# First-pair id broadcast moved from DMA to TensorE, last pair's grams moved ahead of the MLP, evacuation copies reordered

A Trainium2 kernel in raw Bass, reviewed for correctness before it was run.

## The reference

~~~python
import numpy as np
import jax
import jax.numpy as jnp
def _softmax(x, axis=-1):
    return jax.nn.softmax(x, axis=axis)
def _gelu(x):
    return jax.nn.gelu(x, approximate=True)
def _silu(x):
    return jax.nn.silu(x)
def _sigmoid(x):
    return jax.nn.sigmoid(x)
def _layernorm(x, axis=-1, eps=1e-05):
    m = jnp.mean(x, axis=axis, keepdims=True)
    v = jnp.var(x, axis=axis, keepdims=True)
    return (x - m) / jnp.sqrt(v + eps)
def _scatter_add(tgt, idx, src, axis=0):
    return tgt.at[idx].add(src)
def _segment_sum(src, seg, n):
    return jax.ops.segment_sum(src, seg, n)
kernel_name = 'mk_dlrm_tower_d1_rec_r8_f699b3'
def setup_inputs(seed: int=0):
    np.random.seed(seed)
    _w = jnp.asarray
    def _rec_inputs():
        import jax
        import jax.numpy as jnp
        _tk = jax.random.key(seed)
        dense_ctx = jax.random.normal(jax.random.fold_in(_tk, 190), (2048, 16), jnp.float32)
        ids = jnp.stack([jax.random.randint(jax.random.fold_in(_tk, 200 + f), (2048,), 0, v, jnp.int32) for f, v in enumerate([125000, 12500, 12500, 1000, 12500, 1000, 12500, 1000, 1000, 12500, 1250, 1000, 12500, 1000, 1000, 1000, 1250, 12500, 1250, 12500, 12500, 1250, 1000, 1000, 1000, 1000, 1000])], axis=1)
        tbl_0 = 0.05 * jax.random.normal(jax.random.fold_in(_tk, 500 + 0), (125000, 128), jnp.float32)
        tbl_1 = 0.05 * jax.random.normal(jax.random.fold_in(_tk, 500 + 1), (12500, 128), jnp.float32)
        tbl_2 = 0.05 * jax.random.normal(jax.random.fold_in(_tk, 500 + 2), (12500, 128), jnp.float32)
        tbl_3 = 0.05 * jax.random.normal(jax.random.fold_in(_tk, 500 + 3), (1000, 128), jnp.float32)
        tbl_4 = 0.05 * jax.random.normal(jax.random.fold_in(_tk, 500 + 4), (12500, 128), jnp.float32)
        tbl_5 = 0.05 * jax.random.normal(jax.random.fold_in(_tk, 500 + 5), (1000, 128), jnp.float32)
        tbl_6 = 0.05 * jax.random.normal(jax.random.fold_in(_tk, 500 + 6), (12500, 128), jnp.float32)
        tbl_7 = 0.05 * jax.random.normal(jax.random.fold_in(_tk, 500 + 7), (1000, 128), jnp.float32)
        tbl_8 = 0.05 * jax.random.normal(jax.random.fold_in(_tk, 500 + 8), (1000, 128), jnp.float32)
        tbl_9 = 0.05 * jax.random.normal(jax.random.fold_in(_tk, 500 + 9), (12500, 128), jnp.float32)
        tbl_10 = 0.05 * jax.random.normal(jax.random.fold_in(_tk, 500 + 10), (1250, 128), jnp.float32)
        tbl_11 = 0.05 * jax.random.normal(jax.random.fold_in(_tk, 500 + 11), (1000, 128), jnp.float32)
        tbl_12 = 0.05 * jax.random.normal(jax.random.fold_in(_tk, 500 + 12), (12500, 128), jnp.float32)
        tbl_13 = 0.05 * jax.random.normal(jax.random.fold_in(_tk, 500 + 13), (1000, 128), jnp.float32)
        tbl_14 = 0.05 * jax.random.normal(jax.random.fold_in(_tk, 500 + 14), (1000, 128), jnp.float32)
        tbl_15 = 0.05 * jax.random.normal(jax.random.fold_in(_tk, 500 + 15), (1000, 128), jnp.float32)
        tbl_16 = 0.05 * jax.random.normal(jax.random.fold_in(_tk, 500 + 16), (1250, 128), jnp.float32)
        tbl_17 = 0.05 * jax.random.normal(jax.random.fold_in(_tk, 500 + 17), (12500, 128), jnp.float32)
        tbl_18 = 0.05 * jax.random.normal(jax.random.fold_in(_tk, 500 + 18), (1250, 128), jnp.float32)
        tbl_19 = 0.05 * jax.random.normal(jax.random.fold_in(_tk, 500 + 19), (12500, 128), jnp.float32)
        tbl_20 = 0.05 * jax.random.normal(jax.random.fold_in(_tk, 500 + 20), (12500, 128), jnp.float32)
        tbl_21 = 0.05 * jax.random.normal(jax.random.fold_in(_tk, 500 + 21), (1250, 128), jnp.float32)
        tbl_22 = 0.05 * jax.random.normal(jax.random.fold_in(_tk, 500 + 22), (1000, 128), jnp.float32)
        tbl_23 = 0.05 * jax.random.normal(jax.random.fold_in(_tk, 500 + 23), (1000, 128), jnp.float32)
        tbl_24 = 0.05 * jax.random.normal(jax.random.fold_in(_tk, 500 + 24), (1000, 128), jnp.float32)
        tbl_25 = 0.05 * jax.random.normal(jax.random.fold_in(_tk, 500 + 25), (1000, 128), jnp.float32)
        tbl_26 = 0.05 * jax.random.normal(jax.random.fold_in(_tk, 500 + 26), (1000, 128), jnp.float32)
        _rk = jax.random.fold_in(_tk, 7)
        W_top1 = 0.0521996 * jax.random.normal(jax.random.fold_in(_tk, 801), (367, 512), jnp.float32)
        W_top2 = 0.0441942 * jax.random.normal(jax.random.fold_in(_tk, 802), (512, 256), jnp.float32)
        W_top3 = 0.0625 * jax.random.normal(jax.random.fold_in(_tk, 803), (256, 1), jnp.float32)
        b_top1 = jnp.zeros((512,), jnp.float32)
        b_top2 = jnp.zeros((256,), jnp.float32)
        return (dense_ctx, ids, tbl_0, tbl_1, tbl_2, tbl_3, tbl_4, tbl_5, tbl_6, tbl_7, tbl_8, tbl_9, tbl_10, tbl_11, tbl_12, tbl_13, tbl_14, tbl_15, tbl_16, tbl_17, tbl_18, tbl_19, tbl_20, tbl_21, tbl_22, tbl_23, tbl_24, tbl_25, tbl_26, W_top1, b_top1, W_top2, b_top2, W_top3)
    dense_ctx, ids, tbl_0, tbl_1, tbl_2, tbl_3, tbl_4, tbl_5, tbl_6, tbl_7, tbl_8, tbl_9, tbl_10, tbl_11, tbl_12, tbl_13, tbl_14, tbl_15, tbl_16, tbl_17, tbl_18, tbl_19, tbl_20, tbl_21, tbl_22, tbl_23, tbl_24, tbl_25, tbl_26, W_top1, b_top1, W_top2, b_top2, W_top3 = _rec_inputs()
    def _L0_rec_setup():
        import jax, jax.numpy as jnp
        import numpy as np
        NUM_FEATURES = 27
        EMBED_DIM = 128
        BATCH = 4096
        key = jax.random.key(seed)
        inputs = jax.random.normal(key, (BATCH, NUM_FEATURES, EMBED_DIM), dtype=jnp.float32)
        return {'inputs': inputs}
    _L0_rec_all = _L0_rec_setup()
    _L0_rec_in = {k: v for k, v in _L0_rec_all.items() if k in ()}
    del _L0_rec_all
    return {'dense_ctx': dense_ctx, 'ids': ids, 'tbl_0': tbl_0, 'tbl_1': tbl_1, 'tbl_2': tbl_2, 'tbl_3': tbl_3, 'tbl_4': tbl_4, 'tbl_5': tbl_5, 'tbl_6': tbl_6, 'tbl_7': tbl_7, 'tbl_8': tbl_8, 'tbl_9': tbl_9, 'tbl_10': tbl_10, 'tbl_11': tbl_11, 'tbl_12': tbl_12, 'tbl_13': tbl_13, 'tbl_14': tbl_14, 'tbl_15': tbl_15, 'tbl_16': tbl_16, 'tbl_17': tbl_17, 'tbl_18': tbl_18, 'tbl_19': tbl_19, 'tbl_20': tbl_20, 'tbl_21': tbl_21, 'tbl_22': tbl_22, 'tbl_23': tbl_23, 'tbl_24': tbl_24, 'tbl_25': tbl_25, 'tbl_26': tbl_26, 'W_top1': W_top1, 'b_top1': b_top1, 'W_top2': W_top2, 'b_top2': b_top2, 'W_top3': W_top3}
def reference(dense_ctx, ids, tbl_0, tbl_1, tbl_2, tbl_3, tbl_4, tbl_5, tbl_6, tbl_7, tbl_8, tbl_9, tbl_10, tbl_11, tbl_12, tbl_13, tbl_14, tbl_15, tbl_16, tbl_17, tbl_18, tbl_19, tbl_20, tbl_21, tbl_22, tbl_23, tbl_24, tbl_25, tbl_26, W_top1, b_top1, W_top2, b_top2, W_top3):
    import jax
    import jax.numpy as jnp
    def _L0_rec_ref(inputs):
        import jax, jax.numpy as jnp
        import numpy as np
        NUM_FEATURES = 27
        EMBED_DIM = 128
        BATCH = 4096
        interactions = jnp.einsum('bnd,bmd->bnm', inputs, inputs)
        n = inputs.shape[1]
        i, j = jnp.triu_indices(n, k=1)
        return interactions[:, i, j]
    e = jnp.stack([tbl_0[ids[:, 0]], tbl_1[ids[:, 1]], tbl_2[ids[:, 2]], tbl_3[ids[:, 3]], tbl_4[ids[:, 4]], tbl_5[ids[:, 5]], tbl_6[ids[:, 6]], tbl_7[ids[:, 7]], tbl_8[ids[:, 8]], tbl_9[ids[:, 9]], tbl_10[ids[:, 10]], tbl_11[ids[:, 11]], tbl_12[ids[:, 12]], tbl_13[ids[:, 13]], tbl_14[ids[:, 14]], tbl_15[ids[:, 15]], tbl_16[ids[:, 16]], tbl_17[ids[:, 17]], tbl_18[ids[:, 18]], tbl_19[ids[:, 19]], tbl_20[ids[:, 20]], tbl_21[ids[:, 21]], tbl_22[ids[:, 22]], tbl_23[ids[:, 23]], tbl_24[ids[:, 24]], tbl_25[ids[:, 25]], tbl_26[ids[:, 26]]], axis=1)
    z = _L0_rec_ref(e)
    z = z.reshape(z.shape[0], -1)
    h = jnp.concatenate([z, dense_ctx], axis=1)
    h = jnp.maximum(h @ W_top1 + b_top1, 0.0)
    h = jnp.maximum(h @ W_top2 + b_top2, 0.0)
    y = h @ W_top3
    return y
_drawn_inputs = setup_inputs
def setup_inputs(seed=0):
    import zlib
    import numpy as np
    out = dict(_drawn_inputs(seed))
    spreads = {'b_top1': (0.0, 0.1), 'b_top2': (0.0, 0.1)}
    factors = {}
    for name, (base, spread) in spreads.items():
        noise = np.random.default_rng([zlib.crc32(name.encode()), seed]).standard_normal(out[name].shape)
        drawn = base * np.exp(spread * noise) if base else spread * noise
        out[name] = jnp.asarray(drawn.astype(out[name].dtype))
    for name, factor in factors.items():
        out[name] = (out[name] * factor).astype(out[name].dtype)
    return out
~~~

## The kernel before

This version passed the check below.

~~~python
from contextlib import ExitStack
import numpy as np
import concourse.bass as bass
from concourse import mybir
F32 = mybir.dt.float32
F32R = mybir.dt.float32r
I32 = mybir.dt.int32
ALU = mybir.AluOpType
ACT = mybir.ActivationFunctionType
P = 128
BATCH = 2048
NF = 27
DIM = 128
DENSE = 16
HID1, HID2 = 512, 256
M1, M2 = HID1 // P, HID2 // P
TILES = 2
PAIR = TILES * P
PAIRS = BATCH // PAIR
VOCAB_ONEHOT = 1000
ROWS = 125
ROWS_PER = VOCAB_ONEHOT // ROWS
ONEHOT = [3, 5, 7, 8, 11, 13, 14, 15, 22, 23]
GATHERED = [f for f in range(NF) if f not in ONEHOT]
NG, NO = len(GATHERED), len(ONEHOT)
SLOT_FEATURE = GATHERED + ONEHOT
ONEHOT_RING = 3
IDS_HALVES = ((0, NO // 2), (NO // 2, NO))
EMB_BANKS = 3
LOOKUPS_A_BANK = 2
TURNS_A_BANK = 4
LOOKUP_BANKS = -(-NO // LOOKUPS_A_BANK)
TURN_BANKS = -(-NG // TURNS_A_BANK)
PAIR_BANKS = LOOKUP_BANKS + TILES * TURN_BANKS
FIRST_LOOKUP_BANKS = 3
HALVES, ABREAST = 2, 2
QUARTERS = HALVES * ABREAST
GROUPS = P // QUARTERS
GRAM_COLS = ABREAST * NF
HALF_ROWS = P // HALVES
GRAM_PART = HALF_ROWS + GRAM_COLS
GROUPS_A_BANK = 8
GRAM_BANKS = 2
TILE_GRAMS = GROUPS // GROUPS_A_BANK
PAIR_GRAMS = TILES * TILE_GRAMS
RUN = TILES * GROUPS
SHIFTS = 14
FIRSTS = NF - 1
STEP_FIRSTS = (9, 9, 8)
STEPS = len(STEP_FIRSTS)
DENSE_PART = 96
MLP_CHUNKS = M1 + M2 + 1
STAGES = 4
NQ = P
QUAD = 1
DENSE_COLUMN = (STEPS - 1) * P + DENSE_PART
def product_place(first, shift):
    step = min(first // STEP_FIRSTS[0], STEPS - 1)
    place = (shift - 1) * STEP_FIRSTS[step] + first - step * STEP_FIRSTS[0]
    if step == STEPS - 1 and place >= DENSE_PART:
        place += DENSE
    return step, place
def folded_pairs():
    seen, out = set(), []
    for first in range(FIRSTS):
        for shift in range(1, SHIFTS + 1):
            row, other = divmod(first * NF + first + shift, NF)
            pair = frozenset((row, other))
            if pair in seen:
                continue
            seen.add(pair)
            step, place = product_place(first, shift)
            slot = row if place >= row else row - NF
            out.append((step * P + place - slot, slot, other))
    assert len(out) == NF * (NF - 1) // 2
    return out
def build(nc, dense_t, ids_rows, ids_onehot, gathered_tables, onehot_tables, w1, w2, w3, b1, b2, out):
    with ExitStack() as ctx:
        def sb(name, shape, dt=F32):
            return ctx.enter_context(nc.sbuf_tensor(name, shape, dt))
        def sem(name):
            return ctx.enter_context(nc.semaphore(name))
        def bank(name):
            return ctx.enter_context(nc.psum_tensor(name, [P, 512], F32))
        idx = sb("idx", [P, PAIRS, TILES * NG], I32)
        ids_b = sb("ids_b", [P, NO, PAIR], I32)
        rows = sb("rows", [P, TILES, NG, DIM])
        emb = sb("emb", [P, TILES, P, NF])
        gram = sb("gram", [P, ABREAST, NF, RUN])
        z = sb("z", [P, STEPS, PAIR])
        table_hi = sb("table_hi", [P, NO, ROWS_PER, DIM], F32R)
        table_lo = sb("table_lo", [P, NO, ROWS_PER, DIM], F32R)
        onehot = sb("onehot", [P, ONEHOT_RING, ROWS_PER, PAIR], F32R)
        row_id_i = sb("row_id_i", [P, ROWS_PER], I32)
        ident = sb("ident", [P, P])
        w1_sb = sb("w1_sb", [P, STEPS, HID1])
        w2_sb = sb("w2_sb", [P, M1, HID2])
        w3_sb = sb("w3_sb", [P, M2])
        b1_sb = sb("b1_sb", [P, M1])
        b2_sb = sb("b2_sb", [P, M2])
        dense = sb("dense", [P, BATCH])
        h1 = sb("h1", [P, M1, PAIR])
        h2 = sb("h2", [P, M2, PAIR])
        y = sb("y", [1, 2, PAIR])
        products = nc.dram_tensor("products", (2, NF, NF, QUARTERS, RUN), F32)
        part = ROWS_PER * DIM
        gram_flat = gram[:, :, :, :].rearrange("p s j g -> p (s j g)")
        stages = [gram_flat[0:ROWS, k * part:(k + 1) * part] for k in range(STAGES - 1)]
        stages.append(h1[0:ROWS, :, :].rearrange("p m b -> p (m b)"))
        emb_ps = [bank(f"emb_ps{i}") for i in range(EMB_BANKS)]
        gram_ps = [bank(f"gram_ps{i}") for i in range(GRAM_BANKS)]
        mlp_ps = [bank(f"mlp_ps{i}") for i in range(2)]
        row_id = bank("row_id")
        idx_loaded = [sem(f"idx_loaded{i}") for i in range(2)]
        ids_first = [sem(f"ids_first{i}") for i in range(NO)]
        ids_loaded = [sem(f"ids_loaded{i}") for i in range(len(IDS_HALVES))]
        table_loaded = [sem(f"table_loaded{i}") for i in range(NO)]
        weights_loaded = sem("weights_loaded")
        dense_loaded = sem("dense_loaded")
        dense_placed = sem("dense_placed")
        gathered = [[sem(f"gathered{t}_{i}") for i in range(TURN_BANKS)] for t in range(TILES)]
        ident_steps = sem("ident_steps")
        table_rounded = sem("table_rounded")
        table_split = sem("table_split")
        cleared = sem("cleared")
        onehot_ready = sem("onehot_ready")
        looked_up = sem("looked_up")
        turned = sem("turned")
        emb_taken = sem("emb_taken")
        gram_full = sem("gram_full")
        gram_taken = sem("gram_taken")
        products_out = sem("products_out")
        z_loaded = sem("z_loaded")
        mlp_full = sem("mlp_full")
        mlp_taken = sem("mlp_taken")
        y_stored = [sem(f"y_stored{i}") for i in range(2)]
        Z_LOADS = STEPS + 1
        TABLE_PARTS = ((0, 120), (120, ROWS))
        def turn_bank(n):
            return n * TURNS_A_BANK, min(TURNS_A_BANK, NG - n * TURNS_A_BANK)
        def turns_before(p, t, n=0):
            return (p * TILES + t) * TURN_BANKS + n
        def lookups_by(p, n):
            return p * NO + min((n + 1) * LOOKUPS_A_BANK, NO)
        def emb_bank(p, n):
            return p * PAIR_BANKS + n
        def lookup_bank(p, n):
            return n + TURN_BANKS if p == 0 and n >= FIRST_LOOKUP_BANKS else n
        def tile_bank(p, t, n):
            return (FIRST_LOOKUP_BANKS if p == 0 and t == 0 else LOOKUP_BANKS + t * TURN_BANKS) + n
        def tile_end(t):
            return LOOKUP_BANKS + (t + 1) * TURN_BANKS
        block = ctx.enter_context(nc.Block())
        @block.sync
        def _(sp):
            def load_ids(p, half):
                k0, k1 = IDS_HALVES[half]
                sp.dma_start(ids_b[:, k0:k1, :],
                             ids_onehot[k0:k1, p * PAIR:(p + 1) * PAIR].partition_broadcast(P)
                             ).then_inc(ids_loaded[half], 16)
            def load_table(n):
                if n >= STAGES:
                    sp.wait_ge(table_split, n - STAGES + 1)
                table = onehot_tables[n].rearrange("(p j) d -> p (j d)", j=ROWS_PER)
                for p0, p1 in TABLE_PARTS:
                    sp.dma_start(stages[n % STAGES][p0:p1, :], table[p0:p1, :]).then_inc(table_loaded[n], 16)
            def store_products(p):
                sp.wait_ge(gram_taken, (p + 1) * PAIR_GRAMS)
                for q in range(QUARTERS):
                    half, s = divmod(q, ABREAST)
                    row = half * HALF_ROWS + s * NF
                    sp.dma_start(products[p % 2, :, :, q, :], gram[row:row + NF, s, :, :]).then_inc(products_out, 16)
            def entries(p, step, shift0, shift1):
                first = step * STEP_FIRSTS[0]
                offset = (p % 2) * NF * NF * PAIR + (first * (NF + 1) + shift0) * PAIR
                return bass.AP(products, offset, [[PAIR, shift1 - shift0], [(NF + 1) * PAIR, STEP_FIRSTS[step]],
                                                  [1, PAIR]])
            def load_z(p):
                if p > 0:
                    sp.wait_ge(mlp_full, (p - 1) * MLP_CHUNKS + M1)
                sp.wait_ge(products_out, (p + 1) * QUARTERS * 16)
                for step in range(STEPS - 1):
                    n = STEP_FIRSTS[step] * SHIFTS
                    sp.dma_start(z[0:n, step, :], entries(p, step, 1, SHIFTS + 1)).then_inc(z_loaded, 16)
                split = 1 + DENSE_PART // STEP_FIRSTS[-1]
                sp.dma_start(z[0:DENSE_PART, STEPS - 1, :], entries(p, STEPS - 1, 1, split)).then_inc(z_loaded, 16)
                sp.dma_start(z[DENSE_PART + DENSE:P, STEPS - 1, :],
                             entries(p, STEPS - 1, split, SHIFTS + 1)).then_inc(z_loaded, 16)
            def store_y(p):
                sp.wait_ge(mlp_taken, (p + 1) * MLP_CHUNKS)
                sp.dma_start(out[p * PAIR:(p + 1) * PAIR, :].rearrange("n o -> o n"), y[:, p % 2, :]
                             ).then_inc(y_stored[p % 2], 16)
            sp.dma_start(idx[:, 0, :], ids_rows[0, :, :]).then_inc(idx_loaded[0], 16)
            for n in range(NO):
                load_table(n)
                sp.dma_start(ids_b[:, n, :], ids_onehot[n, 0:PAIR].partition_broadcast(P)).then_inc(ids_first[n], 16)
            sp.dma_start(idx[:, 1:PAIRS, :], ids_rows[1:PAIRS, :, :].rearrange("a p f -> p a f")
                         ).then_inc(idx_loaded[1], 16)
            for dst, src in ((w1_sb, w1), (w2_sb, w2), (w3_sb, w3), (b1_sb, b1), (b2_sb, b2)):
                sp.dma_start(dst[:], src).then_inc(weights_loaded, 16)
            sp.dma_start(dense[DENSE_PART:DENSE_PART + DENSE, :], dense_t).then_inc(dense_loaded, 16)
            for p in range(PAIRS + 1):
                if p > 0:
                    store_products(p - 1)
                    load_z(p - 1)
                if p + 1 < PAIRS:
                    for half, (_, k1) in enumerate(IDS_HALVES):
                        sp.wait_ge(onehot_ready, p * NO + k1)
                        load_ids(p + 1, half)
                if p > 0:
                    store_y(p - 1)
            for par in range(2):
                sp.wait_ge(y_stored[par], 16 * (PAIRS // 2))
        @block.gpsimd
        def _(pool):
            nc.gpsimd.memset(ident[:], 0.0).then_inc(ident_steps, 1)
            nc.gpsimd.iota(row_id_i[:], pattern=[[1, ROWS_PER]], base=0,
                           channel_multiplier=ROWS_PER).then_inc(ident_steps, 1)
            pool.wait_ge(ident_steps, 2)
            nc.gpsimd.affine_select(out=ident[:], in_=ident[:], compare_op=ALU.not_equal, fill=1.0,
                                    base=0, pattern=[[-1, P]], channel_multiplier=1).then_inc(ident_steps, 1)
            for p in range(PAIRS):
                if p < 2:
                    pool.wait_ge(idx_loaded[p], 16)
                for t in range(TILES):
                    for n in range(TURN_BANKS):
                        if p > 0:
                            pool.wait_ge(turned, turns_before(p - 1, t, n + 1))
                        first, size = turn_bank(n)
                        for f in range(first, first + size):
                            col = t * NG + f
                            pool.indirect_dma_start(
                                out=rows[:, t, f, :], out_offset=None, in_=gathered_tables[f],
                                in_offset=bass.IndirectOffsetOnAxis(ap=idx[:, p, col:col + 1], axis=0),
                            ).then_inc(gathered[t][n], 16)
        @block.tensor
        def _(pe):
            def free_emb_bank(p, n):
                b = emb_bank(p, n)
                if b >= EMB_BANKS:
                    pe.wait_ge(emb_taken, b - EMB_BANKS + 1)
                return emb_ps[b % EMB_BANKS]
            def look_up(p, n):
                ps = free_emb_bank(p, lookup_bank(p, n))
                for k in range(n * LOOKUPS_A_BANK, min((n + 1) * LOOKUPS_A_BANK, NO)):
                    c0 = k % LOOKUPS_A_BANK * PAIR
                    if p == 0:
                        pe.wait_ge(table_split, k + 1)
                    pe.wait_ge(onehot_ready, p * NO + k + 1)
                    slot = (p * NO + k) % ONEHOT_RING
                    for j in range(ROWS_PER):
                        nc.tensor.matmul(ps[:, c0:c0 + PAIR], table_hi[0:ROWS, k, j, :], onehot[0:ROWS, slot, j, :],
                                         start=j == 0, stop=False)
                        last = nc.tensor.matmul(ps[:, c0:c0 + PAIR], table_lo[0:ROWS, k, j, :],
                                                onehot[0:ROWS, slot, j, :], start=False, stop=j == ROWS_PER - 1)
                    last.then_inc(looked_up, 1)
            def turn(p, t):
                for n in range(TURN_BANKS):
                    ps = free_emb_bank(p, tile_bank(p, t, n))
                    first, size = turn_bank(n)
                    pe.wait_ge(gathered[t][n], (p + 1) * 16 * size)
                    for f in range(size):
                        last = nc.tensor.transpose(ps[:, f * P:(f + 1) * P], rows[:, t, first + f, :], ident[:])
                    last.then_inc(turned, 1)
            def gram_products(p, t):
                pe.wait_ge(emb_taken, emb_bank(p, tile_end(t)))
                for i in range(TILE_GRAMS):
                    a = p * PAIR_GRAMS + t * TILE_GRAMS + i
                    if a >= GRAM_BANKS:
                        pe.wait_ge(gram_taken, a - GRAM_BANKS + 1)
                    ps = gram_ps[a % GRAM_BANKS]
                    for b in range(GROUPS_A_BANK):
                        group = i * GROUPS_A_BANK + b
                        for half in range(HALVES):
                            first = group * QUARTERS + half * ABREAST
                            samples = emb[:, t, first:first + ABREAST, :].rearrange("d s f -> d (s f)")
                            last = nc.tensor.matmul(
                                ps[half * HALF_ROWS:half * HALF_ROWS + GRAM_COLS, b * GRAM_COLS:(b + 1) * GRAM_COLS],
                                samples, samples, start=True, stop=True)
                    last.then_inc(gram_full, 1)
            def free_mlp_bank(chunk):
                if chunk >= 2:
                    pe.wait_ge(mlp_taken, chunk - 1)
                return mlp_ps[chunk % 2]
            def layer1(p):
                pe.wait_ge(dense_placed, p + 1)
                pe.wait_ge(z_loaded, (p + 1) * Z_LOADS * 16)
                for m in range(M1):
                    ps = free_mlp_bank(p * MLP_CHUNKS + m)
                    for s in range(STEPS):
                        k = P if s == STEPS - 1 else STEP_FIRSTS[s] * SHIFTS
                        last = nc.tensor.matmul(ps[:, 0:PAIR], w1_sb[0:k, s, m * P:(m + 1) * P], z[0:k, s, :],
                                                start=s == 0, stop=s == STEPS - 1)
                    last.then_inc(mlp_full, 1)
            def layer2(p):
                pe.wait_ge(mlp_taken, p * MLP_CHUNKS + M1)
                for m in range(M2):
                    ps = free_mlp_bank(p * MLP_CHUNKS + M1 + m)
                    for k in range(M1):
                        last = nc.tensor.matmul(ps[:, 0:PAIR], w2_sb[:, k, m * P:(m + 1) * P], h1[:, k, :],
                                                start=k == 0, stop=k == M1 - 1)
                    last.then_inc(mlp_full, 1)
            def layer3(p):
                pe.wait_ge(mlp_taken, p * MLP_CHUNKS + M1 + M2)
                ps = free_mlp_bank(p * MLP_CHUNKS + M1 + M2)
                for k in range(M2):
                    last = nc.tensor.matmul(ps[0:1, 0:PAIR], w3_sb[:, k:k + 1], h2[:, k, :],
                                            start=k == 0, stop=k == M2 - 1)
                last.then_inc(mlp_full, 1)
            pe.wait_ge(ident_steps, 3)
            pe.wait_ge(cleared, 1)
            for p in range(PAIRS + 1):
                if p < PAIRS:
                    for n in range(LOOKUP_BANKS):
                        if p == 0 and n == FIRST_LOOKUP_BANKS:
                            turn(p, 0)
                        look_up(p, n)
                    if p > 0:
                        turn(p, 0)
                if p > 0:
                    if p == 1:
                        pe.wait_ge(weights_loaded, 5 * 16)
                    layer1(p - 1)
                if p < PAIRS:
                    turn(p, 1)
                if p > 0:
                    layer2(p - 1)
                if p < PAIRS:
                    gram_products(p, 0)
                if p > 0:
                    layer3(p - 1)
                if p < PAIRS:
                    gram_products(p, 1)
        @block.vector
        def _(dve):
            def make_onehot(p, k):
                seq = p * NO + k
                half = 0 if k < IDS_HALVES[0][1] else 1
                if p == 0:
                    dve.wait_ge(ids_first[k], 16)
                else:
                    dve.wait_ge(ids_loaded[half], p * 16)
                if seq >= ONEHOT_RING:
                    dve.wait_ge(looked_up, seq - ONEHOT_RING + 1)
                nc.vector.tensor_tensor(
                    onehot[0:ROWS, seq % ONEHOT_RING, :, :],
                    ids_b[0:ROWS, k, :].unsqueeze(1).broadcast_to([ROWS, ROWS_PER, PAIR]),
                    row_id[0:ROWS, 0:ROWS_PER].unsqueeze(2).broadcast_to([ROWS, ROWS_PER, PAIR]),
                    ALU.is_equal).then_inc(onehot_ready, 1)
            for i in range(GRAM_BANKS):
                last = nc.vector.memset(gram_ps[i][:, :], 0.0)
            last.then_inc(cleared, 1)
            dve.wait_ge(ident_steps, 2)
            nc.vector.tensor_copy(row_id[:, 0:ROWS_PER], row_id_i[:]).then_inc(cleared, 1)
            dve.wait_ge(cleared, 2)
            for n in range(NO):
                dve.wait_ge(table_loaded[n], 16 * len(TABLE_PARTS))
                dve.wait_ge(table_rounded, n + 1)
                nc.vector.tensor_tensor(table_lo[0:ROWS, n, :, :].rearrange("p j d -> p (j d)"), stages[n % STAGES],
                                        table_hi[0:ROWS, n, :, :].rearrange("p j d -> p (j d)").bitcast(F32),
                                        ALU.subtract).then_inc(table_split, 1)
                make_onehot(0, n)
            for p in range(1, PAIRS):
                for k in range(NO):
                    make_onehot(p, k)
        @block.scalar
        def _(act):
            def round_table(n):
                act.wait_ge(table_loaded[n], 16 * len(TABLE_PARTS))
                nc.scalar.copy(table_hi[0:ROWS, n, :, :].rearrange("p j d -> p (j d)"), stages[n % STAGES]
                               ).then_inc(table_rounded, 1)
            def take_lookups(p, n):
                act.wait_ge(looked_up, lookups_by(p, n))
                k0 = n * LOOKUPS_A_BANK
                size = min(LOOKUPS_A_BANK, NO - k0)
                slot = NG + k0
                nc.scalar.copy(emb[:, :, :, slot:slot + size].rearrange("d t b f -> d f (t b)"),
                               emb_ps[emb_bank(p, lookup_bank(p, n)) % EMB_BANKS][:, 0:size * PAIR].rearrange("d (f b) -> d f b", f=size)
                               ).then_inc(emb_taken, 1)
            def take_turned(p, t):
                for n in range(TURN_BANKS):
                    act.wait_ge(turned, turns_before(p, t, n + 1))
                    first, size = turn_bank(n)
                    ps = emb_ps[emb_bank(p, tile_bank(p, t, n)) % EMB_BANKS]
                    nc.scalar.copy(emb[:, t, :, first:first + size].rearrange("d b f -> d f b"),
                                   ps[:, 0:size * P].rearrange("d (f b) -> d f b", f=size)).then_inc(emb_taken, 1)
            def take_gram(p, t):
                if t == 0 and p > 0:
                    act.wait_ge(products_out, p * QUARTERS * 16)
                for i in range(TILE_GRAMS):
                    a = p * PAIR_GRAMS + t * TILE_GRAMS + i
                    act.wait_ge(gram_full, a + 1)
                    g0 = t * GROUPS + i * GROUPS_A_BANK
                    nc.scalar.copy(
                        gram[0:GRAM_PART, :, :, g0:g0 + GROUPS_A_BANK].rearrange("r s j g -> r g (s j)"),
                        gram_ps[a % GRAM_BANKS][0:GRAM_PART, 0:GROUPS_A_BANK * GRAM_COLS].rearrange(
                            "r (g c) -> r g c", c=GRAM_COLS)).then_inc(gram_taken, 1)
            def take_layer1(p):
                for m in range(M1):
                    chunk = p * MLP_CHUNKS + m
                    act.wait_ge(mlp_full, chunk + 1)
                    nc.scalar.activation(h1[:, m, :], mlp_ps[chunk % 2][:, 0:PAIR], ACT.Relu,
                                         bias=b1_sb[:, m:m + 1]).then_inc(mlp_taken, 1)
            def take_layer2(p):
                for m in range(M2):
                    chunk = p * MLP_CHUNKS + M1 + m
                    act.wait_ge(mlp_full, chunk + 1)
                    nc.scalar.activation(h2[:, m, :], mlp_ps[chunk % 2][:, 0:PAIR], ACT.Relu,
                                         bias=b2_sb[:, m:m + 1]).then_inc(mlp_taken, 1)
            def take_layer3(p):
                chunk = p * MLP_CHUNKS + M1 + M2
                act.wait_ge(mlp_full, chunk + 1)
                if p >= 2:
                    act.wait_ge(y_stored[p % 2], p // 2 * 16)
                nc.scalar.copy(y[:, p % 2, :].rearrange("o (g q) -> o q g", q=QUARTERS),
                               mlp_ps[chunk % 2][0:1, 0:PAIR].rearrange("o (q g) -> o q g", q=QUARTERS)
                               ).then_inc(mlp_taken, 1)
            def place_dense(p):
                if p == 0:
                    act.wait_ge(dense_loaded, 16)
                nc.scalar.copy(z[DENSE_PART:DENSE_PART + DENSE, STEPS - 1, :].rearrange("d (q g) -> d q g", q=QUARTERS),
                               dense[DENSE_PART:DENSE_PART + DENSE, p * PAIR:(p + 1) * PAIR].rearrange(
                                   "d (g q) -> d q g", q=QUARTERS)).then_inc(dense_placed, 1)
            ahead = EMB_BANKS * LOOKUPS_A_BANK
            for n in range(ahead):
                round_table(n)
            for p in range(PAIRS + 1):
                if p < PAIRS:
                    for n in range(LOOKUP_BANKS):
                        if p == 0 and n == FIRST_LOOKUP_BANKS:
                            take_turned(p, 0)
                        take_lookups(p, n)
                        if p == 0:
                            for k in range(ahead + n * LOOKUPS_A_BANK, min(ahead + (n + 1) * LOOKUPS_A_BANK, NO)):
                                round_table(k)
                    if p > 0:
                        take_turned(p, 0)
                if p > 0:
                    take_layer1(p - 1)
                if p < PAIRS:
                    place_dense(p)
                    take_turned(p, 1)
                if p > 0:
                    take_layer2(p - 1)
                if p < PAIRS:
                    if p == 0:
                        act.wait_ge(table_split, NO)
                    take_gram(p, 0)
                if p > 0:
                    take_layer3(p - 1)
                if p < PAIRS:
                    take_gram(p, 1)
def layer1_layout(w):
    laid = np.zeros((STEPS, P, HID1), w.dtype)
    for c, row, other in folded_pairs():
        i, j = sorted((SLOT_FEATURE[row], SLOT_FEATURE[other]))
        n = i * NF - i * (i + 1) // 2 + (j - i - 1)
        laid[c // NQ, (c % NQ) * QUAD + row] = w[n]
    q = DENSE_COLUMN % NQ
    laid[DENSE_COLUMN // NQ, q * QUAD:q * QUAD + DENSE] = w[NF * (NF - 1) // 2:]
    return laid.transpose(1, 0, 2)
def kernel(**inputs):
    import concourse.bacc as bacc
    from concourse.bass_utils import run_bass_kernel_spmd
    a = {k: np.asarray(v) for k, v in inputs.items()}
    ids = a["ids"]
    nc = bacc.Bacc("TRN2", target_bir_lowering=False, num_devices=1)
    arrays = {}
    def dram(name, array):
        arrays[name] = np.ascontiguousarray(array)
        return nc.dram_tensor(name, arrays[name].shape, mybir.dt.from_np(arrays[name].dtype),
                              kind="ExternalInput").ap()
    out = nc.dram_tensor("out", (BATCH, 1), F32, kind="ExternalOutput").ap()
    build(
        nc,
        dram("dense_t", a["dense_ctx"].T),
        dram("ids_rows", ids[:, GATHERED].reshape(PAIRS, TILES, P, NG).transpose(0, 2, 1, 3)
             .reshape(PAIRS, P, TILES * NG)),
        dram("ids_onehot", ids[:, ONEHOT].T),
        [dram(f"tbl_{f}_rows", a[f"tbl_{f}"]) for f in GATHERED],
        [dram(f"tbl_{f}_rows", a[f"tbl_{f}"]) for f in ONEHOT],
        dram("w1", layer1_layout(a["W_top1"])),
        dram("w2", a["W_top2"].reshape(M1, P, HID2).transpose(1, 0, 2)),
        dram("w3", a["W_top3"].reshape(M2, P).T),
        dram("b1", a["b_top1"].reshape(M1, P).T),
        dram("b2", a["b_top2"].reshape(M2, P).T),
        out,
    )
    r = run_bass_kernel_spmd(nc, [arrays], core_ids=[0])
    return r.results[0]["out"]
~~~

## The change

The change shortens start-up by replacing ten 128-way broadcast DMAs of the first pair's ids with one small load into idle `z` rows. A cast to fp32 follows, and identity-column matmuls spread each id row over 125 partitions in PSUM banks that are not yet needed. VectorE builds the first one-hots straight from those banks, ahead of each table split. In the last pair the turns and gram products run before the previous pair's MLP. The ScalarE evacuation copies walk their destinations in a more contiguous order.

~~~diff
--- before.py
+++ after.py
@@ -106,14 +106,19 @@
         part = ROWS_PER * DIM
         gram_flat = gram[:, :, :, :].rearrange("p s j g -> p (s j g)")
         stages = [gram_flat[0:ROWS, k * part:(k + 1) * part] for k in range(STAGES - 1)]
         stages.append(h1[0:ROWS, :, :].rearrange("p m b -> p (m b)"))
+        first_ids_i = z[0:NO, 0, :].bitcast(I32)
+        first_ids = z[0:NO, 1, :]
         emb_ps = [bank(f"emb_ps{i}") for i in range(EMB_BANKS)]
         gram_ps = [bank(f"gram_ps{i}") for i in range(GRAM_BANKS)]
         mlp_ps = [bank(f"mlp_ps{i}") for i in range(2)]
         row_id = bank("row_id")
+        spread_ps = [ps[:, c0:c0 + PAIR] for ps in (*gram_ps, *mlp_ps) for c0 in (0, PAIR)]
         idx_loaded = [sem(f"idx_loaded{i}") for i in range(2)]
-        ids_first = [sem(f"ids_first{i}") for i in range(NO)]
+        ids_first = sem("ids_first")
+        ids_first_f = sem("ids_first_f")
+        ids_spread = sem("ids_spread")
         ids_loaded = [sem(f"ids_loaded{i}") for i in range(len(IDS_HALVES))]
         table_loaded = [sem(f"table_loaded{i}") for i in range(NO)]
         weights_loaded = sem("weights_loaded")
         dense_loaded = sem("dense_loaded")
@@ -190,11 +195,11 @@
                 sp.wait_ge(mlp_taken, (p + 1) * MLP_CHUNKS)
                 sp.dma_start(out[p * PAIR:(p + 1) * PAIR, :].rearrange("n o -> o n"), y[:, p % 2, :]
                              ).then_inc(y_stored[p % 2], 16)
             sp.dma_start(idx[:, 0, :], ids_rows[0, :, :]).then_inc(idx_loaded[0], 16)
+            sp.dma_start(first_ids_i, ids_onehot[:, 0:PAIR]).then_inc(ids_first, 16)
             for n in range(NO):
                 load_table(n)
-                sp.dma_start(ids_b[:, n, :], ids_onehot[n, 0:PAIR].partition_broadcast(P)).then_inc(ids_first[n], 16)
             sp.dma_start(idx[:, 1:PAIRS, :], ids_rows[1:PAIRS, :, :].rearrange("a p f -> p a f")
                          ).then_inc(idx_loaded[1], 16)
             for dst, src in ((w1_sb, w1), (w2_sb, w2), (w3_sb, w3), (b1_sb, b1), (b2_sb, b2)):
                 sp.dma_start(dst[:], src).then_inc(weights_loaded, 16)
@@ -306,61 +311,81 @@
                 for k in range(M2):
                     last = nc.tensor.matmul(ps[0:1, 0:PAIR], w3_sb[:, k:k + 1], h2[:, k, :],
                                             start=k == 0, stop=k == M2 - 1)
                 last.then_inc(mlp_full, 1)
+            def spread_ids(k):
+                nc.tensor.matmul(spread_ps[k % len(spread_ps)][0:ROWS, :],
+                                 ident[0:NO, k:k + 1].broadcast_to([NO, ROWS]), first_ids,
+                                 start=True, stop=True).then_inc(ids_spread, 1)
             pe.wait_ge(ident_steps, 3)
             pe.wait_ge(cleared, 1)
+            pe.wait_ge(ids_first_f, 1)
+            for k in range(len(spread_ps)):
+                spread_ids(k)
             for p in range(PAIRS + 1):
                 if p < PAIRS:
                     for n in range(LOOKUP_BANKS):
                         if p == 0 and n == FIRST_LOOKUP_BANKS:
                             turn(p, 0)
                         look_up(p, n)
+                        if p == 0 and n == 0:
+                            for k in range(len(spread_ps), NO):
+                                spread_ids(k)
                     if p > 0:
                         turn(p, 0)
+                if p == PAIRS - 1:
+                    turn(p, 1)
+                    gram_products(p, 0)
+                    gram_products(p, 1)
                 if p > 0:
                     if p == 1:
                         pe.wait_ge(weights_loaded, 5 * 16)
                     layer1(p - 1)
-                if p < PAIRS:
+                if p < PAIRS - 1:
                     turn(p, 1)
                 if p > 0:
                     layer2(p - 1)
-                if p < PAIRS:
+                if p < PAIRS - 1:
                     gram_products(p, 0)
                 if p > 0:
                     layer3(p - 1)
-                if p < PAIRS:
+                if p < PAIRS - 1:
                     gram_products(p, 1)
         @block.vector
         def _(dve):
             def make_onehot(p, k):
                 seq = p * NO + k
                 half = 0 if k < IDS_HALVES[0][1] else 1
                 if p == 0:
-                    dve.wait_ge(ids_first[k], 16)
+                    dve.wait_ge(ids_spread, k + 1)
+                    ids, row = spread_ps[k % len(spread_ps)][0:ROWS, :], row_id_i
                 else:
                     dve.wait_ge(ids_loaded[half], p * 16)
+                    ids, row = ids_b[0:ROWS, k, :], row_id
                 if seq >= ONEHOT_RING:
                     dve.wait_ge(looked_up, seq - ONEHOT_RING + 1)
+                operands = [ids.unsqueeze(1).broadcast_to([ROWS, ROWS_PER, PAIR]),
+                            row[0:ROWS, 0:ROWS_PER].unsqueeze(2).broadcast_to([ROWS, ROWS_PER, PAIR])]
+                if p == 0:
+                    operands.reverse()
                 nc.vector.tensor_tensor(
                     onehot[0:ROWS, seq % ONEHOT_RING, :, :],
-                    ids_b[0:ROWS, k, :].unsqueeze(1).broadcast_to([ROWS, ROWS_PER, PAIR]),
-                    row_id[0:ROWS, 0:ROWS_PER].unsqueeze(2).broadcast_to([ROWS, ROWS_PER, PAIR]),
-                    ALU.is_equal).then_inc(onehot_ready, 1)
+                    *operands, ALU.is_equal).then_inc(onehot_ready, 1)
             for i in range(GRAM_BANKS):
                 last = nc.vector.memset(gram_ps[i][:, :], 0.0)
             last.then_inc(cleared, 1)
+            dve.wait_ge(ids_first, 16)
+            nc.vector.tensor_copy(first_ids, first_ids_i).then_inc(ids_first_f, 1)
             dve.wait_ge(ident_steps, 2)
             nc.vector.tensor_copy(row_id[:, 0:ROWS_PER], row_id_i[:]).then_inc(cleared, 1)
             dve.wait_ge(cleared, 2)
             for n in range(NO):
+                make_onehot(0, n)
                 dve.wait_ge(table_loaded[n], 16 * len(TABLE_PARTS))
                 dve.wait_ge(table_rounded, n + 1)
                 nc.vector.tensor_tensor(table_lo[0:ROWS, n, :, :].rearrange("p j d -> p (j d)"), stages[n % STAGES],
                                         table_hi[0:ROWS, n, :, :].rearrange("p j d -> p (j d)").bitcast(F32),
                                         ALU.subtract).then_inc(table_split, 1)
-                make_onehot(0, n)
             for p in range(1, PAIRS):
                 for k in range(NO):
                     make_onehot(p, k)
         @block.scalar
@@ -373,29 +398,29 @@
                 act.wait_ge(looked_up, lookups_by(p, n))
                 k0 = n * LOOKUPS_A_BANK
                 size = min(LOOKUPS_A_BANK, NO - k0)
                 slot = NG + k0
-                nc.scalar.copy(emb[:, :, :, slot:slot + size].rearrange("d t b f -> d f (t b)"),
-                               emb_ps[emb_bank(p, lookup_bank(p, n)) % EMB_BANKS][:, 0:size * PAIR].rearrange("d (f b) -> d f b", f=size)
+                nc.scalar.copy(emb[:, :, :, slot:slot + size].rearrange("d t b f -> d (t b) f"),
+                               emb_ps[emb_bank(p, lookup_bank(p, n)) % EMB_BANKS][:, 0:size * PAIR].rearrange("d (f b) -> d b f", f=size)
                                ).then_inc(emb_taken, 1)
             def take_turned(p, t):
                 for n in range(TURN_BANKS):
                     act.wait_ge(turned, turns_before(p, t, n + 1))
                     first, size = turn_bank(n)
                     ps = emb_ps[emb_bank(p, tile_bank(p, t, n)) % EMB_BANKS]
-                    nc.scalar.copy(emb[:, t, :, first:first + size].rearrange("d b f -> d f b"),
-                                   ps[:, 0:size * P].rearrange("d (f b) -> d f b", f=size)).then_inc(emb_taken, 1)
+                    nc.scalar.copy(emb[:, t, :, first:first + size],
+                                   ps[:, 0:size * P].rearrange("d (f b) -> d b f", f=size)).then_inc(emb_taken, 1)
             def take_gram(p, t):
                 if t == 0 and p > 0:
                     act.wait_ge(products_out, p * QUARTERS * 16)
                 for i in range(TILE_GRAMS):
                     a = p * PAIR_GRAMS + t * TILE_GRAMS + i
                     act.wait_ge(gram_full, a + 1)
                     g0 = t * GROUPS + i * GROUPS_A_BANK
                     nc.scalar.copy(
-                        gram[0:GRAM_PART, :, :, g0:g0 + GROUPS_A_BANK].rearrange("r s j g -> r g (s j)"),
+                        gram[0:GRAM_PART, :, :, g0:g0 + GROUPS_A_BANK].rearrange("r s j g -> r (s j) g"),
                         gram_ps[a % GRAM_BANKS][0:GRAM_PART, 0:GROUPS_A_BANK * GRAM_COLS].rearrange(
-                            "r (g c) -> r g c", c=GRAM_COLS)).then_inc(gram_taken, 1)
+                            "r (g c) -> r c g", c=GRAM_COLS)).then_inc(gram_taken, 1)
             def take_layer1(p):
                 for m in range(M1):
                     chunk = p * MLP_CHUNKS + m
                     act.wait_ge(mlp_full, chunk + 1)
@@ -434,22 +459,27 @@
                             for k in range(ahead + n * LOOKUPS_A_BANK, min(ahead + (n + 1) * LOOKUPS_A_BANK, NO)):
                                 round_table(k)
                     if p > 0:
                         take_turned(p, 0)
+                if p == PAIRS - 1:
+                    take_turned(p, 1)
+                    take_gram(p, 0)
+                    take_gram(p, 1)
                 if p > 0:
                     take_layer1(p - 1)
                 if p < PAIRS:
                     place_dense(p)
+                if p < PAIRS - 1:
                     take_turned(p, 1)
                 if p > 0:
                     take_layer2(p - 1)
-                if p < PAIRS:
-                    if p == 0:
-                        act.wait_ge(table_split, NO)
+                if p == 0:
+                    act.wait_ge(table_split, NO)
+                if p < PAIRS - 1:
                     take_gram(p, 0)
                 if p > 0:
                     take_layer3(p - 1)
-                if p < PAIRS:
+                if p < PAIRS - 1:
                     take_gram(p, 1)
 def layer1_layout(w):
     laid = np.zeros((STEPS, P, HID1), w.dtype)
     for c, row, other in folded_pairs():
~~~

## The check

The check is the build for the chip, then a run in the instruction-level simulator with its race detector on. The run must end, and the outputs must be finite and agree with the reference within bounds. The ways it can end:

A. it passes
B. a data race: two accesses to the same memory (SBUF, PSUM or DRAM) that nothing orders, a PSUM bank conflict among them
C. a semaphore race: a wait that different increments can meet, or an increment or clear that is not ordered with a wait and can change what the wait sees
D. deadlock or hang: instructions wait on each other for ever, whether the build finds the cycle, the simulator stops, or the run times out
E. NaN or inf turns up in an output or on the way
F. wrong values: finite, but they differ from the reference by more than the check allows
G. a read of memory that was never written or still holds another tile's data, or an access out of bounds
H. the build refuses the kernel: no space, an operand or instruction that the hardware rules do not allow, or a check of the builder such as low-precision accumulation
I. the chip stops the program with an error

## The review, before the run

**PSUM banks of the spread ids (least trusted).** `spread_ps` puts two 256-column slots in each bank of `(*gram_ps, *mlp_ps)`. Slots 0 and 1 share `gram_ps[0]`, and slots 2 and 3 share `gram_ps[1]`.

- TensorE issues `for k in range(len(spread_ps)): spread_ids(k)` with no wait between the eight matmuls.
- VectorE's `make_onehot(0, 0)` waits only `ids_spread >= 1`, then reads `gram_ps[0][0:125, 0:256]`.
- TensorE's next matmul writes `gram_ps[0][0:125, 256:512]`. That is the same bank and the same partitions, and no semaphore orders the write against the read.
- By the Trainium skill's PSUM page, a TensorE write and a VectorE read in one bank and quadrant collide even at disjoint columns.
- The overlap is real in time. The one-hot covers 8 x 256 = 2048 elements per partition and starts as soon as matmul 0 signals, just when matmul 1 runs.
- `make_onehot(0, 2)` against `spread_ids(3)` in `gram_ps[1]` is also unordered, since `seq < ONEHOT_RING` means there is no `looked_up` wait. There the time gap is larger.
- From k = 3 on, `looked_up >= k-2` places the read after all eight first spreads.
- The old kernel handed over whole banks everywhere (`last.then_inc`), so its pass does not show that half-bank handover is accepted.

**Reuse of slots 0 and 1 by k = 8, 9.** These follow `look_up(0, 0)`, which waited `onehot_ready >= 2`, so the old reads are done. `make_onehot(0, 8)` waits `looked_up >= 6`, which is after `spread_ids(9)` in TensorE order. Safe.

**Spread banks against later owners.** `gram_products(0, 0)` follows lookups that waited `onehot_ready >= 10`. `layer1(0)` comes later still. Safe. Gap rows 54..63 of the gram banks now hold ids instead of zeros. They are finite, and `store_products` never stores them.

**`z` as staging.** The DMA is ordered to the cast by `ids_first >= 16`, and the cast to TensorE by `ids_first_f`. `load_z(0)` overwrites the rows only after `products_out`, which follows `gram_taken` and `gram_full`, hence every spread. `place_dense(0)` touches only step 2. Safe.

**Spread values and operands.** Column k of `ident` over ten partitions selects id row k, and integers up to 999 are exact. The compare has int32 SBUF first and fp32 PSUM second, as before, with one PSUM input. `row_id_i` is covered by `ident_steps >= 2`.

**Start-up progress.** `make_onehot(0, k)` needs lookup k-3, whose split and one-hot precede it on VectorE. Loading table n needs split n-4. ScalarE's first six rounds need only splits 0 and 1. Lookup 6 needs emb bank 5 taken, and its turn precedes it on TensorE. No cycle.

**Last pair.** Both TensorE and ScalarE run turn(7,1), gram(7,0), gram(7,1), then layers 1 to 3 of pair 6.
- `take_gram(7, 0)` waits `products_out >= 448`. SP issues `store_products(6)` before it blocks in `store_y(6)`, so there is no deadlock.
- `products[1]` is rewritten by pair 7 after `gram_taken >= 64`. That follows `layer1(5)`, which waited for pair 5's `z` loads.
- `place_dense(7)` still follows `take_layer1(6)`, and `load_z(7)` waits `mlp_full >= 46`. Safe.

**Copies.** In `(t b)` and `(s j)` the strides merge, both sides have equal shapes, and the element mapping is unchanged. The size-1 last turn bank works.

**Counts.** `ids_spread` gets 10 increments against waits 1..10. `ids_first` has one DMA and one wait at 16. `table_split >= NO` still precedes the first gram write over the staged tables.

Remaining build risk is the step-0 stationary operand `ident[0:NO, k:k+1].broadcast_to([NO, ROWS])`, which looks legal.

Chances: A 0.27, B 0.63, C 0.02, D 0.02, E 0.01, F 0.01, G 0.01, H 0.02, I 0.01.

Forecast: B

## The result

The version failed with a data race.

~~~text
PsumBankConflict: PSUM bank conflict (core 0): DVE READ(gram_ps0) and the earlier PE WRITE(gram_ps0) both use PSUM bank 3, partitions 0-31, and nothing orders them: the earlier instruction is PE instruction #2 and engine DVE is only synchronized with PE instructions through #1. Two engines may not access one 2048-byte PSUM bank within the same 32-partition quadrant at the same time, reads included and whether or not their bytes overlap (here partitions 0-124 on PE and 0-124 on DVE): the bank is one single-ported RAM per partition and the hardware does not arbitrate. On trn2 the NEFF runs to completion and NRT reports TRAINIUM_NC_ERROR_TYPE_PSUM_COLLISION (NRT_EXEC_COMPLETED_WITH_ERR, code 1004), a colliding read can return corrupted data and a colliding Activation or DVE write is mostly dropped; measured for every pairing of a PE write, an Activation read or write and a DVE read or write in one block, clean across quadrants and across banks. Order the two with a semaphore wait, or put them on different banks. (neuron-cc's scheduler fences such pairs, in a pass concourse does not run; Tile serializes the accesses to each PSUM bank.)
Prior Instruction I-1122 :  PE Matmult out=[dt.float32@gram_ps0_set+256:[[512, 125], [1, 256]]] in=[dt.float32@z_set+256:[[768, 10], [1, 256]], dt.float32@ident_set+1:[[128, 10], [0, 125]]] start_tensor_calc=True stop_tensor_calc=True tile_size=(32, 128) tile_position=(0, 0)  update:S[ids_spread]++1
Current Instruction I-4345 : DVE TensorTensor wait:S[ids_spread]>=1 out=[dt.float32r@onehot_set:[[6144, 125], [1, 2048]]] in=[dt.int32@row_id_i_set:[[8, 125], [1, 8], [0, 256]], dt.float32@gram_ps0_set:[[512, 125], [0, 8], [1, 256]]] op=AluOpType.is_equal  update:S[onehot_ready]++1
~~~

## The repair

A later version passed the same check. Against the failing version:

~~~diff
--- before.py
+++ after.py
@@ -356,7 +356,7 @@
                 seq = p * NO + k
                 half = 0 if k < IDS_HALVES[0][1] else 1
                 if p == 0:
-                    dve.wait_ge(ids_spread, k + 1)
+                    dve.wait_ge(ids_spread, k // 2 * 2 + 2)
                     ids, row = spread_ps[k % len(spread_ps)][0:ROWS, :], row_id_i
                 else:
                     dve.wait_ge(ids_loaded[half], p * 16)
~~~

## Why

**The fault.** `spread_ps` cuts each of four PSUM banks into two slots of 256 columns: `spread_ps = [ps[:, c0:c0 + PAIR] for ps in (*gram_ps, *mlp_ps) for c0 in (0, PAIR)]`. Slots 0 and 1 therefore lie in `gram_ps[0]`, and slots 2 and 3 in `gram_ps[1]`. Each matmul in `spread_ids` signals by itself, with `.then_inc(ids_spread, 1)`. VectorE's wait on that count goes no further than the slot it reads: `dve.wait_ge(ids_spread, k + 1)`.

**Order of events.**
- TensorE passes its three starting waits and issues eight `spread_ids` matmuls with no wait between them.
- The matmul of k = 0 writes columns 0 to 255 of `gram_ps[0]` and raises `ids_spread` to 1.
- That lets `make_onehot(0, 0)` start reading those columns.
- The matmul of k = 1 writes columns 256 to 511 of the same bank. Nothing orders it against the read.

**The message.** It names this pair.
- The prior instruction writes `gram_ps0_set+256` with the stationary operand `ident_set+1`. The offset and the identity column both say k = 1.
- The current instruction waits for `S[ids_spread]>=1` and reads `gram_ps0_set` from its start, so k = 0.
- Three `emb_ps` banks are allocated first, which puts `gram_ps0` at bank 3.
- Both sides use partitions 0 to 124. The columns do not overlap, but the rule is kept per bank and quadrant.

**Other trips.**
- k = 2 has the same gap. It waits for 3, while `spread_ids(3)` writes the other half of `gram_ps[1]`. The `looked_up` wait is absent there, because `seq >= ONEHOT_RING` first holds at 3. The run stopped earlier, so no run shows this second conflict.
- For odd k the awaited count already covers both halves.
- For k = 4 and 6, `looked_up >= k - 2` comes from a lookup that TensorE issues after all eight first spreads.
- For k = 8, `looked_up >= 6` comes after `spread_ids(9)`.

**The repair.** One line changes: `dve.wait_ge(ids_spread, k // 2 * 2 + 2)`. The awaited counts become 2, 2, 4, 4, 6, 6, 8, 8, 10, 10. Each first-pair one-hot now starts reading its bank after the matmuls of both ids k // 2 * 2 and k // 2 * 2 + 1 have finished. While it reads bank 3, TensorE's remaining first spreads go to the other three banks.

The second use of `gram_ps[0]`, by k = 8 and 9, comes after `look_up(0, 0)`. That lookup waits for `onehot_ready` to reach 2, so both old reads are finished.

This is a cure and not a silencing, because it adds the missing order between the write and the read. Only the raised waits at k = 0 and k = 2 add order that was lacking. At k = 4, 6 and 8 they repeat what `looked_up` already gave.

The new waits close no cycle. The first eight spreads need nothing from `make_onehot`. The last two follow `look_up(0, 0)`, which adds waits for the one-hots and splits of lookups 0 and 1, and VectorE issues those before `make_onehot(0, 8)`.

**Not involved.** The staging of ids in `z`, the swapped operands, the last pair's new order and the reordered ScalarE copies are unchanged in the later version, which passed.

**Not settled.** Whether raising the wait at k = 0 alone would have run into the k = 2 conflict was not run. Nor was the other natural layout, with adjacent k in different banks.

## On a chip

Yes, it can do harm when the two accesses meet in time: by the Trainium skill's page on PSUM, a TensorE write and a VectorE read in one bank and quadrant raise a collision error even at disjoint columns, and colliding reads mostly return wrong data. The second matmul follows directly behind the one whose completion starts the read, so an overlap is likely, but no chip run of this kernel is shown.

## The review in hindsight

The review was right, in both the letter and the place. The deciding step was to map slots to banks, "Slots 0 and 1 share `gram_ps[0]`", and then to set the wait `ids_spread >= 1` against the next matmul into the same bank. It applied the bank rule rather than asking whether the bytes overlap. It also found the second gap at k = 2 and showed why `looked_up` closes the later trips, so the repair's raised waits at k = 4, 6 and 8 are redundant.

One support is loosely worded. The review says the old kernel handed over whole banks through `last.then_inc`. In `look_up`, that increment comes once per half bank. The whole-bank handover lies in the consumer's wait, `lookups_by(p, n)`, which counts both lookups of a bank. The conclusion is unaffected. The comparison even points at the repair: signal per half, but wait for the pair.

## What to carry to other kernels

When several small results are packed into one PSUM bank, every write by another engine into the same bank and quadrant must be ordered before or after the read, not just the write of the columns it reads. List slot, bank and awaited count for each trip, and look for an access by another engine to the same bank and quadrant that the awaited count does not cover and that nothing orders after the read. Check the first trips separately, because ring waits that order the later trips are often skipped there.
